# A change to a kernel

A Trainium2 kernel in raw Bass. Each change is traced through the code before it is run; then its result is given, and at the end why.

## The inputs

From the reference program:

~~~python
kernel_name = 'mk_flamingo_gated_d1_seqx_r4_f24a72'
~~~

The reference program's inputs, by name, type and shape:

~~~text
x: float32 [32, 128, 512]
ctx_1024: float32 [32, 128, 256]
fside_BxSx2_0: float32 [32, 128, 2]
g_xattn: float32 [1]
g_ffn: float32 [1]
L0_xattn_Wq: float32 [512, 512]
L0_xattn_Wkv: float32 [256, 1024]
L0_xattn_Wout: float32 [512, 512]
L0_xattn_bout: float32 [512]
L0_ffn_w1: float32 [2048, 512]
L0_ffn_b1: float32 [2048]
L0_ffn_ln_g: float32 [2048]
L0_ffn_ln_b: float32 [2048]
L0_ffn_w2: float32 [512, 2048]
L0_ffn_b2: float32 [512]
~~~

## The kernel

This version passes the check below. Parts that the changes do not touch are left out, as marked.

~~~python
from contextlib import ExitStack
import numpy as np
import concourse.bass as bass
from concourse import mybir
F32 = mybir.dt.float32
F32R = mybir.dt.float32r
BF16 = mybir.dt.bfloat16
F16 = mybir.dt.float16
U32 = mybir.dt.uint32
ALU = mybir.AluOpType
ACT = mybir.ActivationFunctionType
AX_X = mybir.AxisListType.X
AX_XY = mybir.AxisListType.XY
P = 128
# ... lines 15 to 19 left out
F16_BASE = 1536.0
# ... lines 21 to 26 left out
def at_least(eng, sem, value):
    if not (isinstance(value, int) and value <= 0):
        eng.wait_ge(sem, value)
def wait_apart(eng, sem, value, passed):
    eng.wait_ge(sem, value)
    if not isinstance(value, int):
        eng.sem_inc(passed, 1)
class Steps:
    def __init__(self, eng, sem, base):
        self.eng, self.sem, self.count = eng, sem, base
    def then(self, ins, apart=None):
        self.count = self.count + 1
        ins.then_inc(self.sem, 1)
# ... lines 40 to 43 left out
def build(nc, x, ctx_in, pos, g_xattn, g_ffn, Wq, Wkv, Wout, bout, w1, b1, ln_g, ln_b, w2, b2, out):
    NT, S, D = x.shape
    DC = ctx_in.shape[2]
    F = w1.shape[0]
    HD = D // HEADS
    assert S == P and HD == 16 and D == 512
    KD, KC, KF = D // P, DC // P, F // P
    NF = F // 512
    AXES = pos.shape[2]
    HALF = HD // AXES // 2
# ... lines 54 to 57 left out
    with ExitStack() as keep:
        def sb(name, shape, dt=F32):
            return keep.enter_context(nc.sbuf_tensor(name, shape, dt))
        def sem(name):
            return keep.enter_context(nc.semaphore(name))
        identf = sb("identf", [P, P])
        identb = sb("identb", [P, P], BF16)
        identh = sb("identh", [P, P], F16)
# ... lines 66 to 69 left out
        w1T = sb("w1T", [P, KD, F], BF16)
        w2T = sb("w2T", [P, KF, D], BF16)
        Wqh, Wql = sb("Wqh", [P, KD, D], F32R), sb("Wql", [P, KD, D], F32R)
        Wkvh, Wkvl = sb("Wkvh", [P, KC, 2 * D], F32R), sb("Wkvl", [P, KC, 2 * D], F32R)
        Woh, Wol = sb("Woh", [P, KD, D], F32R), sb("Wol", [P, KD, D], F32R)
# ... lines 75 to 87 left out
        with ExitStack() as tmp:
# ... lines 89 to 92 left out
            stage = tb("stage", [P, KF * D])
            tern = tb("tern", [P, KF * D], BF16)
            neg = tb("neg", [P, KF * D], BF16)
# ... lines 96 to 108 left out
            ps_t = [tmp.enter_context(nc.psum_tensor(f"ps_t{n}", [P, 8, P], BF16)) for n in range(4)]
# ... lines 110 to 131 left out
            NB = 4
            groups = [(0, g) for g in range(KF * KD // 8)] + [(1, g) for g in range(KF * KD // 8)]
            with nc.Block() as block:
                @block.sync
                def _(sp):
                    sp.dma_start(stage[:, :].rearrange("p (j d) -> p j d", d=D), w1_v).then_inc(s_stage, 16)
                    for dst, src in ((g_row, ln_g), (b_row, ln_b), (bout_row, bout), (b2_row, b2)):
                        sp.dma_start(dst[:, :], src.partition_broadcast(P)).then_inc(s_small, 16)
                    sp.wait_ge(s_b1z, 1)
                    for n in range(NF):
# ... lines 142 to 150 left out
                    sp.dma_start(stage[:, 0:KD * D].rearrange("p (c n) -> p c n", n=D),
# ... lines 152 to 154 left out
                    sp.dma_start(stage[:, 4096:4096 + KD * D].rearrange("p (c n) -> p c n", n=D),
                                 Wout.rearrange("(c p) n -> p c n", p=P)).then_inc(s_stage, 16)
                @block.gpsimd
                def _(pool):
# ... lines 159 to 166 left out
                def _(dve):
# ... lines 168 to 180 left out
                    dve.wait_ge(s_b1, 16 * NF)
# ... lines 182 to 185 left out
                    step.then(dve.tensor_tensor(b1f[:, :], b1f[:, :], b1h[:, :], ALU.subtract))
# ... lines 187 to 191 left out
                    for j in range(HALF):
                        freq = float(np.float32(ROPE_BASE) ** np.float32(-j / HALF))
                        ins = dve.tensor_scalar(ang[:, :, j::HALF], posT[:, :, :], freq, None, ALU.mult)
                        if j < HALF - 1:
                            ins.then_inc(s_steps, 1)
                            step.count += 1
                    step.then(ins)
                    for shift, dst in ((0.0, red), (float(np.pi / 2), redc)):
# ... lines 200 to 206 left out
                        step.then(dve.tensor_scalar(turn[:, :, :], turn[:, :, :], ROUND, None, ALU.subtract))
                        step.then(dve.scalar_tensor_tensor(dst[:, :, :], turn[:, :, :], -TWO_PI_HI, ang[:, :, :],
                                                           ALU.mult, ALU.add))
                        step.then(dve.scalar_tensor_tensor(dst[:, :, :], turn[:, :, :], -TWO_PI_LO, dst[:, :, :],
                                                           ALU.mult, ALU.add))
                        if shift != 0.0:
                            step.then(dve.tensor_scalar(dst[:, :, :], dst[:, :, :], shift, None, ALU.add))
                        lim = 3.1415925
                        step.then(dve.tensor_scalar(dst[:, :, :], dst[:, :, :], lim, -lim, ALU.min, ALU.max))
                    dve.sem_inc(s_red, 1)
                    def ternary(n):
# ... lines 218 to 224 left out
                        if n:
                            dve.wait_ge(s_wt, KF * KD // 8)
# ... lines 227 to 230 left out
                        step.then(dve.tensor_tensor(tern[:, :], tern[:, :], neg[:, :], ALU.subtract))
# ... lines 232 to 235 left out
                    dve.tensor_reduce(wmax[:, 0:1], stage[:, 0:KD * D], AX_X, ALU.max,
# ... lines 237 to 240 left out
                    for n, (_, hi, lo) in enumerate(mats):
                        dve.wait_ge(s_hi, n + 1)
                        dve.tensor_tensor(lo[:, :, :].rearrange("p c n -> p (c n)"),
                                          stage[:, 2048 * n:2048 * (n + 1)],
                                          hi[:, :, :].rearrange("p c n -> p (c n)").bitcast(F32),
                                          ALU.subtract).then_inc(s_split, 1)
# ... lines 247 to 260 left out
                def _(act):
# ... lines 262 to 268 left out
                    act.activation(b1s[:, :], b1f[:, :], ACT.Copy)
                    for n, (m, g) in enumerate(groups):
                        act.wait_ge(s_wt, n + 1)
                        dst = (w1T[:, g % KD, 1024 * (g // KD):1024 * (g // KD) + 1024] if m == 0
                               else w2T[:, 2 * g:2 * g + 2, :].rearrange("p a n -> p (a n)"))
                        act.activation(dst, ps_t[n % NB][:, :, :].rearrange("p a n -> p (a n)"),
                                       ACT.Copy).then_inc(s_wtc, 1)
                    act.wait_ge(s_stage, 16 * 5)
                    for n, (_, hi, lo) in enumerate(mats):
                        act.activation(hi[:, :, :].rearrange("p c n -> p (c n)"),
                                       stage[:, 2048 * n:2048 * (n + 1)], ACT.Copy).then_inc(s_hi, 1)
                @block.tensor
                def _(pe):
# ... lines 282 to 286 left out
                    for n, (m, g) in enumerate(groups):
# ... lines 288 to 292 left out
                        for b in range(8):
                            if m == 0:
                                blk = tern[:, :].rearrange("p (j d) -> p j d", d=D)[
                                    :, 8 * (g // KD) + b, P * (g % KD):P * (g % KD) + P]
# ... lines 297 to 299 left out
                            ins = pe.transpose(ps_t[n % NB][:, b, :], blk, identb[:, :])
                        ins.then_inc(s_wt, 1)
# ... lines 302 to 310 left out
        xTh, xTl = sb("xTh", [P, KD, P], F32R), sb("xTl", [P, KD, P], F32R)
# ... lines 312 to 315 left out
        halves = [sb(f"halves{n}", [P, HEADS, 4, HD], F16) for n in range(2)]
        LO = (1, 2)
        QT = sb("QT", [P, PAIRS, P], F16)
        KT = sb("KT", [P, PAIRS, P], F16)
# ... lines 320 to 323 left out
        mT = sb("mT", [P, P], BF16)
# ... lines 325 to 328 left out
        aTh, aTl = sb("aTh", [P, KD, P], F32R), sb("aTl", [P, KD, P], F32R)
# ... lines 330 to 335 left out
        r3T = sb("r3T", [P, P], F32R)
        xqT = sb("xqT", [P, KD, P], BF16)
        xb2 = [sb(f"xb2_{n}", [P, D]) for n in range(2)]
        hid = [sb(f"hid{n}", [P, F]) for n in range(2)]
        sc_c = {n: sb(f"scc_{n}", [P, 1]) for n in ("sum", "neg_mu", "var", "rstd", "ms", "rms", "clip", "scale",
                                                "mul", "dq")}
        sums = sb("sums", [P, 4])
        amax3, ssq3 = sb("amax3", [P, 2]), sb("ssq3", [P, 2])
        zqT = sb("zqT", [P, KF, P], BF16)
        y_out = [sb(f"y_out{n}", [P, D]) for n in range(2)]
        bank = [keep.enter_context(nc.psum_tensor(f"bank{n}", [P, 512], F32)) for n in range(8)]
        bS, bO, bR = bank[0:2], bank[2:4], bank[4:8]
# ... lines 348 to 371 left out
        s_vs = sem("s_vs")
# ... lines 373 to 375 left out
        s_mTp = sem("s_mTp")
        s_mT = sem("s_mT")
# ... lines 378 to 385 left out
        s_o = sem("s_o")
        s_x1 = sem("s_x1")
        s_ln2 = sem("s_ln2")
        s_rs2 = sem("s_rs2")
        s_x1n = sem("s_x1n")
# ... lines 391 to 397 stand in the diff
        s_var3 = sem("s_var3")
        s_zg = sem("s_zg")
        s_zs = sem("s_zs")
        s_z = sem("s_z")
        s_amax = sem("s_amax")
        s_ssq = sem("s_ssq")
        s_rs1 = sem("s_rs1")
        s_rstd3, s_rms3 = sem("s_rstd3"), sem("s_rms3")
# ... lines 406 to 412 stand in the diff
        s_hi3 = sem("s_hi3")
        s_dve_passed, s_pool_passed = sem("s_dve_passed"), sem("s_pool_passed")
        STK = 4
        LN_STEPS, TAB_STEPS, NORM_STEPS, RS1_STEPS, RS2_STEPS, Q1_STEPS = 2, 7, 2, 3, 7, 4
        INV_STEPS, RMS3_STEPS, QZ_STEPS = 3, 3, 4
        HF = F // 2
# ... lines 419 to 432 left out
        def loads_done(t, par):
            return 16 * (t // 2 + 1) if isinstance(t, int) else t * 8 + (16 - 8 * par)
        def integers(t, width):
            return t[:, :].bitcast(F16)[:, 0:2 * width:2]
        with nc.Block() as block:
            @block.sync
            def _(sp):
                def body(b, par, on):
                    l, _, _, _, _, e = stages(b)
                    rp = (par + 1) % 2
                    if on[0]:
                        at_least(sp, s_xn, l - 1)
                        at_least(sp, s_xb, l - 1)
                        sp.dma_start(x_in[par][:, :], x[l, :, :]).then_inc(s_x[par], 16)
                        at_least(sp, s_cTp, l - 1)
                        at_least(sp, s_cmax, l - 1)
                        sp.dma_start(c_in[par][:, :], ctx_in[l, :, :]).then_inc(s_c[par], 16)
                    if on[5]:
                        sp.wait_ge(s_out, e + 1)
                        sp.dma_start(out[e, :, :], y_out[rp][:, :]).then_inc(s_store[rp], 16)
# ... lines 453 to 456 left out
            def _(pe):
                def split_terms(dst, hT, lT, Wh, Wl, chunks, cols, signal):
                    terms = [(s, w, c) for s, w in ((hT, Wh), (hT, Wl), (lT, Wh)) for c in range(chunks)]
                    for n, (s, w, c) in enumerate(terms):
                        ins = pe.matmul(dst, s[:, c, :], w[:, c, cols], start=(n == 0),
                                        stop=(n == len(terms) - 1))
                        if n == len(terms) - 1:
                            ins.then_inc(signal, 1)
                        yield
                def some(steps, n):
                    for _ in range(n):
                        if next(steps, 0) == 0:
                            return
                def body(b, par, on):
                    l, r, _, c, d, e = stages(b)
                    rp = (par + 1) % 2
                    ON_L, ON_R, ON_B, ON_C, ON_D, ON_E = on
                    def shifted_chunk(k):
                        if k == 0:
                            pe.wait_ge(s_mT, b + 1)
# ... lines 477 to 479 left out
                        for p in range(4):
                            pair = 4 * (k // 2) + p
                            dst = bS[k % 2][:, P * p:P * p + P]
                            pe.matmul(dst, KT[row:row + 64, pair, :], QT[row:row + 64, pair, :],
                                      start=True, stop=False)
                            ins = pe.matmul(dst, sel[row:row + 64, 4 * k + p:4 * k + p + 1].broadcast_to([64, P]),
                                            mT[row:row + 64, :], start=False, stop=True)
                        ins.then_inc(s_ST, 1)
                    def value_chunk(k):
                        pe.wait_ge(s_exp, b * NCH + k + 1)
                        if k == 0:
                            pe.wait_ge(s_vs, b + 1)
                            at_least(pe, s_x1, b)
                        for p in range(4):
                            head = 8 * (k // 2) + 2 * p + k % 2
                            ins = pe.matmul(bO[k // 4][32 * p:32 * p + 32, P * (k % 4):P * (k % 4) + P],
                                            v_sb[par][:, head, :], probs[k % 2][:, p, :], start=True, stop=True)
                        ins.then_inc(s_PV, 1)
                    def projections():
                        pe.wait_ge(s_xTh, r + 1)
                        pe.wait_ge(s_xTl, r + 1)
                        yield from split_terms(bR[1][:, :], xTh, xTl, Wqh, Wql, KD, slice(0, D), s_q)
# ... lines 502 to 512 stand in the diff
                            pe.transpose(bR[0][:, :].bitcast(F16)[:, P * j:P * j + P],
                                         rows[:, P * j:P * j + P], identh[:, :])
                        pe.wait_ge(s_inv, INV_STEPS * (c + 1))
                        pe.transpose(bR[0][:, 256:256 + P], r3[:, :], identf[:, :]).then_inc(s_xqTp, 1)
# ... lines 517 to 528 stand in the diff
                                ins = pe.matmul(dst[:, :], xqT[:, kc, :], w1T[:, kc, 512 * n:512 * n + 512],
                                                start=False, stop=(kc == KD - 1))
                                if kc == KD - 1:
                                    ins.then_inc(s_h, 1)
                                yield
                    def stack_chunk(n):
# ... lines 535 to 538 left out
                        for m in range(8):
                            pair = 8 * (n % 2) + m
                            src = halves[n // 2][:, 2 * pair:2 * pair + 2, :, :].rearrange("p h s d -> p (h s d)")
                            ins = pe.transpose(bS[n % 2][:, :].bitcast(F16)[:, P * m:P * m + P], src,
                                               identh[:, :])
                        ins.then_inc(s_stk, 1)
                    def score_chunk(k):
# ... lines 546 to 551 left out
                        for p in range(4):
                            pair = 4 * (k // 2) + p
                            ins = pe.matmul(bS[k % 2][:, P * p:P * p + P], QT[row:row + 64, pair, :],
                                            KT[row:row + 64, pair, :], start=True, stop=True)
                        ins.then_inc(s_S, 1)
                    def hidden_rows():
                        pe.wait_ge(s_zq, d + 1)
                        rows = integers(hid[par], F)
                        for half in range(2):
                            if ON_R:
                                pe.wait_ge(s_rope, 2 * r + half + 1)
                            for j in range(8):
                                m = 8 * half + j
# ... lines 565 to 580 stand in the diff
                            yield
                    def out_projection():
                        pe.wait_ge(s_norm, NORM_STEPS * (b + 1))
                        for j in range(KD):
                            ins = pe.transpose(bO[1][:, P * j:P * j + P], attn[:, P * j:P * j + P],
                                               identf[:, :])
                        ins.then_inc(s_aTp, 1)
                        yield
                        pe.wait_ge(s_aTh, b + 1)
# ... lines 590 to 607 stand in the diff
                            for j in range(4):
                                ins = pe.transpose(bO[half][:, P * j:P * j + P],
                                                   oT[:, half, P * j:P * j + P], identf[:, :])
                            ins.then_inc(s_oq, 1)
# ... lines 612 to 638 stand in the diff
                        pe.wait_ge(s_c[par], loads_done(l, par))
# ... lines 640 to 646 stand in the diff
                        ins.then_inc(s_cTp, 1)
                    some(ffn, 99)
                    if ON_R:
                        pe.wait_ge(s_nm, 2 * r + 2)
                        if ON_B:
                            pe.wait_ge(s_aTh, b + 1)
                            pe.wait_ge(s_aTl, b + 1)
                        pe.transpose(bO[1][:, :].bitcast(BF16)[:, 0:P],
                                     nm[:, :, :, :].rearrange("p a b h -> p (a b h)"),
                                     identb[:, :]).then_inc(s_mTp, 1)
                run(pe, body)
            @block.scalar
            def _(act):
# ... lines 660 to 666 stand in the diff
                        act.wait_ge(s_ST, b * NCH + k + 1)
                        at_least(act, s_PV, b * NCH + k - 1)
                        act.activation(probs[k % 2][:, :, :].rearrange("p a n -> p (a n)"), bS[k % 2][:, :],
                                       ACT.Exp, scale=e_scale[par][:, 0:1]).then_inc(s_exp, 1)
                    def values_out(half):
                        act.wait_ge(s_PV, b * NCH + 4 * half + 4)
                        act.activation(oT[:, half, :], bO[half][:, :], ACT.Copy).then_inc(s_oT, 1)
                    def high_half(n):
                        at_least(act, s_zero, 2)
                        act.wait_ge(s_roped, 2 * r + n + 1)
                        act.activation(halves[n][:, :, 0:3:2, :] if n == 0 else halves[n][:, :, 0:2, :],
                                       roped[n][:, :].rearrange("p (h d) -> p h d", d=HD).unsqueeze(2)
                                       .broadcast_to([P, HEADS, 2, HD]), ACT.Copy).then_inc(s_qhi, 1)
                    def stack_out(n):
                        act.wait_ge(s_stk, STK * r + n + 1)
                        act.activation((QT if n < 2 else KT)[:, 0:8, :].rearrange("p c n -> p (c n)"),
# ... lines 683 to 754 stand in the diff
                                       accum_out=sc_c["var"][:, :]).then_inc(s_var3, 1)
                    if ON_R:
                        fetch_table(ACT.Exp)
                    if ON_L:
                        act.wait_ge(s_xTp, l + 1)
                        act.activation(xTh[:, :, :].rearrange("p c n -> p (c n)"), bR[1][:, :],
                                       ACT.Copy).then_inc(s_xTh, 1)
# ... lines 762 to 770 stand in the diff
                for n in range(2):
                    pool.memset(halves[n][:, :, 3, :], 0.0).then_inc(s_zero, 1)
                    pool.memset(v_sb[n][:, :, HD:2 * HD], 1.0).then_inc(s_one, 1)
                def inverse_root(step, dst, src, scale):
                    step.then(pool.tensor_scalar(dst, src, scale, EPS, ALU.mult, ALU.add))
                    step.then(pool.tensor_tensor(dst, dst, neg_half[:, :], ALU.pow))
                def body(b, par, on):
                    l, r, _, c, d, e = stages(b)
                    rp = (par + 1) % 2
                    ON_L, ON_R, ON_B, ON_C, ON_D, ON_E = on
                    def plus_bias(half):
                        cols = slice(HF * half, HF * half + HF)
                        pool.wait_ge(s_zs, d + 1)
                        pool.tensor_tensor(hid[par][:, cols], hid[par][:, cols], b_row[:, cols],
                                           ALU.add).then_inc(s_z, 1)
                    if ON_C:
                        at_least(pool, s_xq, c)
# ... lines 788 to 792 left out
                        at_least(pool, s_aTp, c + 1)
# ... lines 794 to 800 left out
                    if ON_D:
                        pool.wait_ge(s_rstd3, 2 * d + 2)
                        wait_apart(pool, s_zg, d + 1, s_pool_passed)
                        pool.tensor_scalar(hid[par][:, :], hid[par][:, :], sc_c["rstd"][:, 0:1], 1.0, ALU.mult,
                                           ALU.mult).then_inc(s_zs, 1)
                    if ON_R:
# ... lines 807 to 810 left out
                    if ON_C:
# ... lines 812 to 814 left out
                    if ON_D:
                        plus_bias(0)
                    if ON_R:
                        for n in range(2):
                            pool.wait_ge(s_qhi, 2 * r + n + 1)
                            pool.wait_ge(s_roped, 2 * r + n + 1)
                            pool.tensor_tensor(halves[n][:, :, LO[n], :],
                                               roped[n][:, :].rearrange("p (h d) -> p h d", d=HD),
                                               halves[n][:, :, 0, :], ALU.subtract).then_inc(s_qlo, 1)
                    if ON_D:
                        plus_bias(1)
                    if ON_L:
                        at_least(pool, s_xTp, l)
# ... lines 828 to 832 left out
                        wait_apart(pool, s_x[par], loads_done(l, par), s_pool_passed)
                        pool.tensor_scalar(xn[:, :], x_in[par][:, :], neg_mu1[:, 0:1], rs1[:, 0:1], ALU.add,
                                           ALU.mult).then_inc(s_xn, 1)
                    if ON_D:
                        step = Steps(pool, s_rms3, RMS3_STEPS * d)
                        at_least(pool, s_qz, QZ_STEPS * d)
                        pool.wait_ge(s_ssq, 2 * d + 2)
                        step.then(pool.tensor_tensor(sc_c["ms"][:, :], ssq3[:, 0:1], ssq3[:, 1:2], ALU.add),
                                  apart=s_pool_passed)
                        inverse_root(step, sc_c["rms"][:, :], sc_c["ms"][:, :], 1.0 / F)
                    if ON_L:
                        at_least(pool, s_tab, TAB_STEPS * l)
# ... lines 845 to 847 left out
                    if ON_R:
                        pool.wait_ge(s_x[rp], loads_done(r, rp))
                        at_least(pool, s_x1, r - 1)
                        pool.tensor_tensor(xb[rp][:, :], x_in[rp][:, :], bout_row[:, :], ALU.add).then_inc(s_xb, 1)
                    if ON_C:
                        if ON_E:
                            pool.wait_ge(s_out, e + 1)
                        pool.wait_ge(s_x1, c + 1)
                        pool.tensor_tensor(xb2[rp][:, :], x1[:, :], b2_row[:, :], ALU.add).then_inc(s_xb2, 1)
                        pool.wait_ge(s_gelu, c + 1)
                        pool.tensor_tensor(sc_c["neg_mu"][:, :], sc_c["sum"][:, :], neg_inv_f[:, :],
                                           ALU.mult).then_inc(s_mu3, 1)
                        wait_apart(pool, s_var3, c + 1, s_pool_passed)
                        inverse_root(Steps(pool, s_rstd3, 2 * c), sc_c["rstd"][:, :], sc_c["var"][:, :], 1.0 / F)
                run(pool, body)
            @block.vector
            def _(dve):
                def body(b, par, on):
                    l, r, _, c, d, e = stages(b)
                    rp = (par + 1) % 2
                    ON_L, ON_R, ON_B, ON_C, ON_D, ON_E = on
                    def low_part(dst, src_ps, hi, ready, count, signal):
                        dve.wait_ge(ready, count)
                        dve.tensor_tensor(dst[:, :, :].rearrange("p c n -> p (c n)"), src_ps,
                                          hi[:, :, :].rearrange("p c n -> p (c n)").bitcast(F32),
                                          ALU.subtract).then_inc(signal, 1)
                    def rotate(n):
                        src, cs, sn, ready = ((bR[1], cs_q, sn_q, s_q), (bR[2], cs_k, sn_k, s_k))[n]
                        def view(t):
                            return t[:, :].rearrange("p (h f e) -> p h f e", f=NANG, e=2)
                        if n == 0:
                            dve.wait_ge(s_tab, TAB_STEPS * (r + 1))
                            at_least(dve, s_qlo, 2 * r)
                        dve.wait_ge(ready, r + 1)
                        dve.tensor_tensor(view(rope_c[n]), view(src),
                                          cs[:, :].unsqueeze(1).unsqueeze(3).broadcast_to([P, HEADS, NANG, 2]),
                                          ALU.mult)
                        dve.tensor_tensor(view(rope_s[n]), view(src)[:, :, :, ::-1],
                                          sn[:, :, :].unsqueeze(1).broadcast_to([P, HEADS, NANG, 2]),
                                          ALU.mult).then_inc(s_rope, 1)
                    def largest(half):
                        dve.wait_ge(s_z, 2 * d + half + 1)
                        dve.tensor_reduce(amax3[:, half:half + 1], hid[par][:, HF * half:HF * half + HF], AX_X,
                                          ALU.max, apply_absolute_value=True).then_inc(s_amax, 1)
                    def stack_out(n):
# ... lines 893 to 898 stand in the diff
                                          bS[k % 2][:, :].rearrange("p (a n) -> p a n", n=P), AX_X, ALU.max,
                                          negate=True).then_inc(s_max, 1)
                    if ON_D:
# ... lines 902 to 917 stand in the diff
                        dve.wait_ge(s_x1n, c + 1)
                        q1.then(dve.tensor_reduce(sc_b["amax"][:, :], x1n[:, :], AX_X, ALU.max,
                                                  apply_absolute_value=True))
                        dve.wait_ge(s_rs2, RS2_STEPS * (c + 1))
# ... lines 922 to 926 left out
                        dve.tensor_scalar(dq1[rp][:, :], sc_b["clip"][:, :], inv_sw[:, 0:1], 1.0 / QMAX, ALU.mult,
                                          ALU.mult).then_inc(s_inv, 1)
                    if ON_L:
                        ln1 = Steps(dve, s_ln1, l * LN_STEPS)
                        dve.wait_ge(s_x[par], loads_done(l, par))
                        ln1.then(dve.bn_stats(st1[:, :], x_in[par][:, :]), apart=s_dve_passed)
                        dve.bn_aggr(mv1[:, :], st1[:, :]).then_inc(s_ln1, 1)
                    if ON_C:
                        dve.wait_ge(s_inv, INV_STEPS * c + 1)
                        inv.count = INV_STEPS * c + 1
                        inv.then(dve.reciprocal(sc_b["inv_dq"][:, :], dq1[rp][:, :]))
                        r3_v = r3[:, :].rearrange("p (n c) -> p n c", c=32)
                        inv_v = sc_b["inv_dq"][:, :].unsqueeze(1)
                        at_least(dve, s_xqTp, c)
                        dve.tensor_single_scalar(r3_v[:, :, 0:3:2].bitcast(U32),
                                                 inv_v.broadcast_to([P, NF, 2]).bitcast(U32),
                                                 0xFFFFF000, ALU.bitwise_and).then_inc(s_hi3, 1)
                    if ON_L:
                        dve.wait_ge(s_c[par], loads_done(l, par))
                        at_least(dve, s_call, l)
                        dve.tensor_reduce(cmax[:, :], c_in[par][:, :], AX_X, ALU.max,
                                          apply_absolute_value=True).then_inc(s_cmax, 1)
                    if ON_C:
                        dve.wait_ge(s_hi3, c + 1)
                        dve.tensor_tensor(r3_v[:, :, 1], sc_b["inv_dq"][:, :].broadcast_to([P, NF]),
# ... lines 952 to 957 stand in the diff
                        if ON_C:
                            dve.wait_ge(s_xqTp, c + 1)
                        for half in range(2):
                            dve.wait_ge(s_oq, 2 * b + half + 1)
                            ins = dve.reciprocal(rden[:, 16 * half:16 * half + 16],
                                                 bO[half][:, :].rearrange("p (g e) -> p g e", e=32)[:, :, HD])
                        ins.then_inc(s_norm, 1)
                        dve.wait_ge(s_norm, NORM_STEPS * b + 1)
                        for half in range(2):
                            for o in range(2):
                                src = bO[half][:, :].rearrange("p (j o q e) -> p j o q e", j=2, o=2, q=4)[
                                    :, :, o, :, 0:HD]
                                den = rden[:, 16 * half:16 * half + 16].rearrange(
                                    "p (j o q) -> p j o q", j=2, o=2)[:, :, o, :]
                                dst = attn[:, 256 * half:256 * half + 256].rearrange(
                                    "p (j q o d) -> p j q o d", j=2, q=4, o=2)[:, :, :, o, :]
                                ins = dve.tensor_tensor(dst, src, den.unsqueeze(3).broadcast_to([P, 2, 4, HD]),
                                                        ALU.mult)
                        ins.then_inc(s_norm, 1)
                    if ON_R:
                        stack_out(3)
                    if ON_D:
                        largest(1)
                    if ON_R:
                        maximum(0)
                        maximum(1)
                    if ON_D:
# ... lines 985 to 987 left out
                        step.then(dve.tensor_scalar(sc_c["clip"][:, :], amax3[:, 0:1], amax3[:, 1:2],
                                                    sc_c["rms"][:, 0:1], ALU.max, ALU.mult))
                        step.then(dve.tensor_scalar(sc_c["clip"][:, :], sc_c["clip"][:, :], CLIP, None, ALU.max))
                        step.then(dve.reciprocal(sc_c["scale"][:, :], sc_c["clip"][:, :]))
                        step.then(dve.tensor_scalar(sc_c["mul"][:, :], sc_c["scale"][:, :], QMAX,
                                                    sc_c["rms"][:, 0:1], ALU.mult, ALU.mult))
                        dve.tensor_scalar(sc_c["dq"][:, :], sc_c["clip"][:, :], dq2_row[:, 0:1], 1.0 / QMAX,
                                          ALU.mult, ALU.mult).then_inc(s_dq2, 1)
                        dve.wait_ge(s_ssq, 2 * d + 2)
                        dve.tensor_scalar(hid[par][:, :], hid[par][:, :], sc_c["mul"][:, 0:1], ROUND_F16,
                                          ALU.mult, ALU.add).then_inc(s_zq, 1)
                    if ON_R:
                        maximum(2)
                    if ON_B:
                        low_part(aTl, bO[1][:, :], aTh, s_aTh, b + 1, s_aTl)
# ... lines 1003 to 1007 left out
                                                       0x7F800000, ALU.bitwise_and)
                        yield dve.tensor_tensor(cpow[:, :], cpow[:, :], wk_pow[:, :], ALU.mult)
                        yield dve.reciprocal(crec[:, :], cpow[:, :])
                    steps = table_steps() if ON_L else iter(())
# ... lines 1012 to 1017 stand in the diff
                    if ON_L:
                        dve.tensor_tensor(e_scale[par][:, :], cpow[:, :], q_unscale[:, :], ALU.mult).then_inc(s_tab, 1)
                        cos_t, sin_t = cosT[:, l, :], sinT[:, l, :, :]
                        dve.tensor_scalar(cs_q[:, :], cos_t, q_range[:, 0:1], None, ALU.mult)
                        dve.tensor_scalar(sn_q[:, :, :], sin_t, q_range[:, 0:1], None, ALU.mult).then_inc(s_tab, 1)
                    if ON_R:
                        step = Steps(dve, s_nm, 2 * r)
                        twice = neg_max[:, :].unsqueeze(1).broadcast_to([P, 2, HEADS])
                        dve.wait_ge(s_max, NCH * (r + 1))
                        step.then(dve.tensor_copy(nm[:, :, 0, :], twice))
                        dve.tensor_tensor(nm[:, :, 1, :], twice, nm[:, :, 0, :], ALU.subtract).then_inc(s_nm, 1)
                    if ON_L:
# ... lines 1030 to 1035 stand in the diff
                        dve.wait_ge(s_o, b + 1)
                        at_least(dve, s_xb2, b)
                        at_least(dve, s_x1n, b)
                        dve.wait_ge(s_xb, b + 1)
                        dve.scalar_tensor_tensor(x1[:, :], bO[0][:, :], tgate[:, 0:1], xb[par][:, :], ALU.mult,
# ... lines 1041 to 1067 left out
~~~

## The check

Each version is built for the chip and then run in the instruction-level simulator with its race detector on. The run must end, and the outputs must be finite and agree with the reference within bounds. A version can fail by a data race, a semaphore race, a deadlock, NaN or inf, wrong values, a read of memory that it has not written, or a refusal by the build. The simulator fills memory that was never written with NaN and refuses most reads of bytes that still belong to an earlier tile.

## Change 1, to the kernel above

~~~diff
--- before.py
+++ after.py
@@ -391,7 +391,7 @@
         s_q1 = sem("s_q1")
         s_inv = sem("s_inv")
         s_xq = sem("s_xq")
-        s_xqTp, s_xqT = sem("s_xqTp"), sem("s_xqT")
+        s_xqTp, s_xqT, s_r3T = sem("s_xqTp"), sem("s_xqT"), sem("s_r3T")
         s_h = sem("s_h")
         s_silu, s_gelu = sem("s_silu"), sem("s_gelu")
         s_mu3 = sem("s_mu3")
@@ -406,7 +406,8 @@
         s_qz = sem("s_qz")
         s_dq2 = sem("s_dq2")
         s_zq = sem("s_zq")
-        s_zqTp, s_zqT = sem("s_zqTp"), sem("s_zqT")
+        s_zqTp = sem("s_zqTp")
+        s_zqT = [sem("s_zqT0"), sem("s_zqT1")]
         s_y = sem("s_y")
         s_xb2 = sem("s_xb2")
         s_out = sem("s_out")
@@ -502,11 +503,12 @@
                         pe.wait_ge(s_cTh, r + 1)
                         pe.wait_ge(s_cTl, r + 1)
                         yield from split_terms(bR[2][:, :], cTh, cTl, Wkvh, Wkvl, KC, slice(0, D), s_k)
-                        if ON_E:
-                            pe.wait_ge(s_out, e + 1)
+                        at_least(pe, s_silu, c * NF)
                         yield from split_terms(bR[3][:, :], cTh, cTl, Wkvh, Wkvl, KC, slice(D, 2 * D), s_v)
                     def quantised_row():
                         pe.wait_ge(s_xq, c + 1)
+                        if ON_E:
+                            pe.wait_ge(s_out, e + 1)
                         at_least(pe, s_silu, c * NF)
                         rows = integers(x1n, D)
                         for j in range(KD):
@@ -517,12 +519,13 @@
                     def hidden():
                         for n in range(NF):
                             if n == 0:
-                                if ON_R:
-                                    pe.wait_ge(s_vs, r + 1)
-                                pe.wait_ge(s_xqT, 2 * c + 2)
+                                pe.wait_ge(s_xqT, c + 1)
+                                pe.wait_ge(s_r3T, c + 1)
+                            if n == 1 and ON_R:
+                                pe.wait_ge(s_vs, r + 1)
                             if n >= 2:
                                 pe.wait_ge(s_silu, c * NF + n - 1)
-                            dst = bR[3] if n % 2 == 0 else bR[0]
+                            dst = bR[0] if n % 2 == 0 else bR[3]
                             pe.matmul(dst[:, :], r3T[32 * n:32 * n + 3, :], b1s[32 * n:32 * n + 3, :],
                                       start=True, stop=False)
                             for kc in range(KD):
@@ -565,16 +568,16 @@
                                 ins = pe.transpose(bR[1 + half][:, :].bitcast(F16)[:, P * j:P * j + P],
                                                    rows[:, P * m:P * m + P], identh[:, :])
                             ins.then_inc(s_zqTp, 1)
-                    def ffn_out():
-                        if ON_R:
-                            pe.wait_ge(s_vs, r + 1)
-                        if ON_C:
-                            pe.wait_ge(s_silu, NF * c + 3)
-                        at_least(pe, s_out, d)
-                        for m in range(KF):
-                            if m % 8 == 0:
-                                pe.wait_ge(s_zqT, 2 * d + m // 8 + 1)
-                            ins = pe.matmul(bR[3][:, :], zqT[:, m, :], w2T[:, m, :], start=(m == 0),
+                    def ffn_out(half):
+                        if half == 0:
+                            if ON_C:
+                                pe.wait_ge(s_silu, NF * c + 3)
+                            at_least(pe, s_out, d)
+                            pe.wait_ge(s_zqT[0], d + 1)
+                        else:
+                            pe.wait_ge(s_zqT[1], e + 1)
+                        for m in range(8 * half, 8 * half + 8):
+                            ins = pe.matmul(bR[0][:, :], zqT[:, m, :], w2T[:, m, :], start=(m == 0),
                                             stop=(m == KF - 1))
                             if m == KF - 1:
                                 ins.then_inc(s_y, 1)
@@ -590,18 +593,26 @@
                         pe.wait_ge(s_aTl, b + 1)
                         yield from split_terms(bO[0][:, :], aTh, aTl, Woh, Wol, KD, slice(0, D), s_o)
                     proj = projections() if ON_R else iter(())
+                    ffn = ffn_out(1) if ON_E else iter(())
+                    hid_steps = hidden() if ON_C else iter(())
                     for k in range(NCH + 1):
                         if ON_B and k < NCH:
                             shifted_chunk(k)
-                        some(proj, 5)
+                        some(proj, (6, 6, 3, 3, 0, 2, 4, 0, 0)[k])
+                        some(ffn, (0, 0, 1, 2, 5, 0, 0, 0, 0)[k])
+                        if ON_C and k == 6:
+                            quantised_row()
                         if ON_B and k:
                             value_chunk(k - 1)
-                        if ON_C and k == 6:
-                            quantised_row()
+                        if k == 7:
+                            some(hid_steps, 4)
                     some(proj, 99)
+                    some(ffn, 99)
+                    some(hid_steps, 2)
                     if ON_R:
                         stack_chunk(0)
                         stack_chunk(1)
+                    some(hid_steps, 2)
                     if ON_B:
                         for half in range(2):
                             pe.wait_ge(s_oT, 2 * b + half + 1)
@@ -612,27 +623,24 @@
                     if ON_R:
                         stack_chunk(2)
                         stack_chunk(3)
-                    hid_steps = hidden() if ON_C else iter(())
                     outp = out_projection() if ON_B else iter(())
-                    ffn = ffn_out() if ON_D else iter(())
+                    ffn = ffn_out(0) if ON_D else iter(())
                     for k in range(NCH):
                         if ON_R:
                             score_chunk(k)
-                        if k < 4:
-                            some(hid_steps, 4)
+                        some(hid_steps, 4)
                         if k >= 1:
-                            some(outp, (0, 1, 2, 2, 3, 3, 3, 0)[k])
-                        if k == 3 and ON_D:
+                            some(outp, (0, 1, 0, 3, 3, 3, 3, 0)[k])
+                        if k == 5 and ON_D:
                             hidden_rows()
-                        if k >= 4:
-                            some(ffn, (3, 4, 4, 3)[k - 4])
+                    some(hid_steps, 99)
                     some(outp, 99)
                     if ON_L:
                         pe.wait_ge(s_xn, l + 1)
                         if ON_R:
                             pe.wait_ge(s_rope, 2 * r + 1)
                         if ON_D:
-                            pe.wait_ge(s_zqT, 2 * d + 1)
+                            pe.wait_ge(s_zqT[0], d + 1)
                         for j in range(KD):
                             ins = pe.transpose(bR[1][:, P * j:P * j + P], xn[:, P * j:P * j + P], identf[:, :])
                         ins.then_inc(s_xTp, 1)
@@ -640,7 +648,7 @@
                         if ON_R:
                             pe.wait_ge(s_rope, 2 * r + 2)
                         if ON_D:
-                            pe.wait_ge(s_zqT, 2 * d + 2)
+                            pe.wait_ge(s_zqT[1], d + 1)
                         for j in range(KC):
                             ins = pe.transpose(bR[2][:, P * j:P * j + P], c_in[par][:, P * j:P * j + P],
                                                identf[:, :])
@@ -660,7 +668,7 @@
                 def body(b, par, on):
                     l, r, _, c, d, e = stages(b)
                     rp = (par + 1) % 2
-                    ON_L, ON_R, ON_B, ON_C, ON_D, _ = on
+                    ON_L, ON_R, ON_B, ON_C, ON_D, ON_E = on
                     def fetch_table(func):
                         act.activation(table_probe[:, :], neg_half[:, :], func)
                     def exponential(k):
@@ -683,72 +691,67 @@
                                        bS[0][:, :].bitcast(F16), ACT.Copy).then_inc(s_stc[0], 1)
                     def squares(half):
                         act.wait_ge(s_z, 2 * d + half + 1)
-                        at_least(act, s_zqTp, 2 * d)
-                        act.activation(hid[rp][:, HF * half:HF * half + HF], hid[par][:, HF * half:HF * half + HF],
+                        if ON_E:
+                            act.wait_ge(s_y, e + 1)
+                        act.activation(zqT[:, 8 * half:8 * half + 8, :].rearrange("p c n -> p (c n)"),
+                                       hid[par][:, HF * half:HF * half + HF],
                                        ACT.Square, accum_out=ssq3[:, half:half + 1]).then_inc(s_ssq, 1)
                     def silu(n):
                         act.wait_ge(s_h, c * NF + n + 1)
-                        if ON_D:
-                            act.wait_ge(s_ssq, 2 * d + 2)
-                        act.activation(hid[rp][:, 512 * n:512 * n + 512], (bR[3] if n % 2 == 0 else bR[0])[:, :],
+                        at_least(act, s_zqTp, 2 * (c - 1) if isinstance(c, int) else c * 2 - 2)
+                        act.activation(hid[rp][:, 512 * n:512 * n + 512], (bR[0] if n % 2 == 0 else bR[3])[:, :],
                                        ACT.Silu, scale=dq1[rp][:, 0:1]).then_inc(s_silu, 1)
-                    def rows_out(half):
-                        act.wait_ge(s_zqTp, 2 * d + half + 1)
-                        act.activation(zqT[:, 8 * half:8 * half + 8, :].rearrange("p c n -> p (c n)"),
-                                       bR[1 + half][:, :].bitcast(F16), ACT.Copy,
-                                       bias=-F16_BASE).then_inc(s_zqT, 1)
                     if ON_B:
                         for k in range(5):
                             exponential(k)
                     if ON_R:
                         high_half(0)
+                    if ON_B:
+                        exponential(5)
+                    if ON_R:
+                        high_half(1)
+                    if ON_B:
+                        values_out(0)
+                        exponential(6)
+                    if ON_R:
                         act.wait_ge(s_v, r + 1)
                         at_least(act, s_one, 2)
                         act.activation(v_sb[rp][:, :, 0:HD], bR[3][:, :].rearrange("p (h d) -> p h d", d=HD),
                                        ACT.Copy).then_inc(s_vs, 1)
-                        high_half(1)
                     if ON_B:
-                        exponential(5)
-                        values_out(0)
-                        exponential(6)
+                        exponential(7)
+                    if ON_C:
+                        fetch_table(ACT.Silu)
+                    if ON_B:
+                        values_out(1)
+                    if ON_R:
+                        stack_out(0)
+                    if ON_C:
+                        silu(0)
                     if ON_D:
                         squares(0)
-                    if ON_B:
-                        exponential(7)
-                    if ON_C:
-                        act.wait_ge(s_xqTp, c + 1)
-                        act.activation(xqT[:, :, :].rearrange("p c n -> p (c n)"),
-                                       bR[0][:, :].bitcast(F16)[:, 0:KD * P], ACT.Copy,
-                                       bias=-F16_BASE).then_inc(s_xqT, 1)
-                        act.activation(r3T[:, :], bR[0][:, 256:256 + P], ACT.Copy).then_inc(s_xqT, 1)
-                    if ON_B:
-                        values_out(1)
-                    if ON_R:
-                        stack_out(0)
+                    if ON_R:
+                        stack_out(2)
+                    if ON_C:
+                        silu(1)
                     if ON_D:
                         squares(1)
-                    if ON_R:
-                        stack_out(2)
-                    if ON_C:
-                        fetch_table(ACT.Silu)
+                    if ON_C:
+                        silu(2)
                     if ON_B:
                         act.wait_ge(s_aTp, b + 1)
                         act.activation(aTh[:, :, :].rearrange("p c n -> p (c n)"), bO[1][:, :],
                                        ACT.Copy).then_inc(s_aTh, 1)
                     if ON_C:
-                        silu(0)
-                        silu(1)
-                        silu(2)
-                    if ON_D:
-                        rows_out(0)
-                    if ON_C:
                         silu(3)
-                    if ON_D:
-                        rows_out(1)
-                    if ON_C:
                         act.wait_ge(s_silu, NF * (c + 1))
                         act.activation(hid[rp][:, :], hid[rp][:, :], ACT.Gelu,
                                        accum_out=sc_c["sum"][:, :]).then_inc(s_gelu, 1)
+                    if ON_D:
+                        act.wait_ge(s_zqTp, 2 * d + 1)
+                        act.activation(zqT[:, 0:8, :].rearrange("p c n -> p (c n)"),
+                                       bR[1][:, :].bitcast(F16), ACT.Copy, bias=-F16_BASE).then_inc(s_zqT[0], 1)
+                    if ON_C:
                         act.wait_ge(s_mu3, c + 1)
                         at_least(act, s_zqTp, 2 * c)
                         act.activation(hid[par][:, :], hid[rp][:, :], ACT.Square, bias=sc_c["neg_mu"][:, 0:1],
@@ -762,9 +765,6 @@
                         act.wait_ge(s_cTp, l + 1)
                         act.activation(cTh[:, :, :].rearrange("p c n -> p (c n)"), bR[2][:, 0:KC * P],
                                        ACT.Copy).then_inc(s_cTh, 1)
-                    if ON_R:
-                        act.wait_ge(s_mTp, r + 1)
-                        act.activation(mT[:, :], bO[1][:, :].bitcast(BF16)[:, 0:P], ACT.Copy).then_inc(s_mT, 1)
                 run(act, body)
             @block.gpsimd
             def _(pool):
@@ -893,6 +893,11 @@
                         dve.wait_ge(s_stk, STK * r + n + 1)
                         dve.tensor_copy((QT if n < 2 else KT)[:, 8:16, :].rearrange("p c n -> p (c n)"),
                                         bS[1][:, :].bitcast(F16)).then_inc(s_stc[1], 1)
+                    def rows_out():
+                        dve.wait_ge(s_ssq, 2 * d + 2)
+                        dve.wait_ge(s_zqTp, 2 * d + 2)
+                        dve.tensor_scalar(zqT[:, 8:16, :].rearrange("p c n -> p (c n)"), bR[2][:, :].bitcast(F16),
+                                          F16_BASE, None, ALU.subtract).then_inc(s_zqT[1], 1)
                     def maximum(k):
                         dve.wait_ge(s_S, r * NCH + k + 1)
                         dve.tensor_reduce(neg_max[:, 4 * k:4 * k + 4],
@@ -902,16 +907,16 @@
                         dve.wait_ge(s_var3, d + 1)
                         dve.scalar_tensor_tensor(hid[par][:, :], hid[par][:, :], sc_c["neg_mu"][:, 0:1],
                                                  g_row[:, :], ALU.add, ALU.mult).then_inc(s_zg, 1)
+                    if ON_R:
+                        rotate(0)
+                        rotate(1)
                     if ON_E:
                         dve.wait_ge(s_dq2, e + 1)
                         dve.wait_ge(s_y, e + 1)
                         dve.wait_ge(s_xb2, e + 1)
                         at_least(dve, s_store[rp], 16 * (e // 2) if isinstance(e, int) else e * 8 - 8 * rp)
-                        dve.scalar_tensor_tensor(y_out[rp][:, :], bR[3][:, :], sc_c["dq"][:, 0:1],
+                        dve.scalar_tensor_tensor(y_out[rp][:, :], bR[0][:, :], sc_c["dq"][:, 0:1],
                                                  xb2[rp][:, :], ALU.mult, ALU.add).then_inc(s_out, 1)
-                    if ON_R:
-                        rotate(0)
-                        rotate(1)
                     if ON_C:
                         q1 = Steps(dve, s_q1, Q1_STEPS * c)
                         inv = Steps(dve, s_inv, INV_STEPS * c)
@@ -952,6 +957,12 @@
                                           r3_v[:, :, 0], ALU.subtract).then_inc(s_inv, 1)
                     if ON_D:
                         largest(0)
+                    if ON_C:
+                        dve.wait_ge(s_xqTp, c + 1)
+                        dve.tensor_scalar(xqT[:, :, :].rearrange("p c n -> p (c n)"),
+                                          bR[0][:, :].bitcast(F16)[:, 0:KD * P], F16_BASE, None,
+                                          ALU.subtract).then_inc(s_xqT, 1)
+                        dve.tensor_copy(r3T[:, :], bR[0][:, 256:256 + P]).then_inc(s_r3T, 1)
                     if ON_R:
                         stack_out(1)
                     if ON_B:
@@ -1012,6 +1023,8 @@
                     for k in range(3, NCH):
                         if ON_R:
                             maximum(k)
+                        if k == 6 and ON_D:
+                            rows_out()
                         ins = next(steps, None)
                         if ins is not None:
                             tab.then(ins)
@@ -1030,6 +1043,10 @@
                         dve.tensor_scalar(cs_k[:, :], cos_t, crec[:, 0:1], RANGE, ALU.mult, ALU.mult)
                         dve.tensor_scalar(sn_k[:, :, :], sin_t, crec[:, 0:1], RANGE, ALU.mult,
                                           ALU.mult).then_inc(s_tab, 1)
+                    if ON_R:
+                        dve.wait_ge(s_mTp, r + 1)
+                        dve.tensor_copy(mT[:, :], bO[1][:, :].bitcast(BF16)[:, 0:P]).then_inc(s_mT, 1)
+                    if ON_L:
                         low_part(xTl, bR[1][:, :], xTh, s_xTh, l + 1, s_xTl)
                         low_part(cTl, bR[2][:, 0:KC * P], cTh, s_cTh, l + 1, s_cTl)
                     if ON_B:
~~~

### Trace

1. The hunks, in order.
   - Semaphores: `s_r3T` is new, and `s_zqT` becomes a pair.
   - PE `projections`: the v projection (`bR[3]`) drops the `s_out` wait and takes `s_silu >= c*NF`. `quantised_row` (`bR[0]`) takes the `s_out` wait.
   - PE `hidden`: even n goes to `bR[0]`, odd n to `bR[3]`, with waits on `s_xqT`, `s_r3T`, `s_vs`.
   - PE `ffn_out(half)`: output moves to `bR[0]`, split over two trips.
   - PE schedule tuples change; the L transposes use `s_zqT[0]` and `s_zqT[1]`.
   - ACT: `squares` writes into `zqT`, `silu` waits on `s_zqTp`, the order changes, and the xqT, r3T and mT copies and half of rows_out leave.
   - DVE: gains `rows_out`, the xqT/r3T copies and the mT copy; `y_out` moves after `rotate`.

2. Stage numbers. `rp`/`par` use and the counts fit l=b+2, r=b+1, c=b-1, d=b-2, e=b-3; the definition of `stages` is left out. The e of one trip is the d of the trip before.

3. Step counts. `mats` slices `stage` by 2048 per matrix, so KC*1024=2048 and KC=2. Projections yield 12+6+6=24, and (6,6,3,3,0,2,4,0,0) sums to 24. `s_q` comes at k=1, `s_k` at k=3 (18 steps), `s_v` at k=6. ffn 0+0+1+2+5=8, so `s_y` fires at k=4. Out projection 1+12=13, which the tuple also sums to. `hidden` has 16: 4 at k=7, then 2+2, then 4+4.

4. Does anything touch `bR[0]` while the ffn sum is half done? Half 0 (m=0..7, start at m=0) ends trip b, half 1 runs at k=2..4 of trip b+1. In between PE writes `bO[1]`, `bR[1..3]` and `bS`. The next `bR[0]` writer is `quantised_row`, which has `pe.wait_ge(s_out, e + 1)`, and DVE raises `s_out` from the `y_out` read. Half 0 itself waits `s_silu >= NF*c+3`, which covers silu(2), the last reader of `bR[0]`, and `s_out >= d`. The sum is undisturbed.

5. `hidden` hazards. n=0 overwrites the transposes in `bR[0]`; both DVE readers are waited on (`s_xqT`, `s_r3T`, c+1 each). n=1 writes `bR[3]` after `s_vs >= r+1`. n=2 waits `s_silu >= 4c+1` (silu(0), `bR[0]`); n=3 waits `4c+2` (silu(1), `bR[3]`). v into `bR[3]` waits silu(3) of c-1. In warm-up with c<0 that wait vanishes: at b=0 v of r=1 starts at k=5, after `value_chunk(0)` waited `s_vs >= 1`. Ordered there too.

6. Who writes xqT and r3T over old reads? DVE waits `s_xqTp >= c+1`, raised by a PE transpose issued after the previous hidden matmuls; the Trainium skill's tensor-engine page says matmuls start and complete in program order, so the old reads are finished. Operands: fp16 PSUM in, BF16 out, and fp32 PSUM to F32R in SBUF. DVE may read PSUM in any dtype and the outputs are in SBUF. Subtracting F16_BASE equals the old bias.

7. `zqT` as scratch for `squares`: could PE still be reading it? Both halves are read by the ffn of e, and `act.wait_ge(s_y, e + 1)` follows its last matmul. With E off and D on there has been no earlier ffn. Half 1 is then rewritten by DVE after `s_ssq >= 2d+2`; half 0 by ACT after `s_zqTp >= 2d+1`, which descends from `s_zq`, which waited `s_ssq >= 2d+2`. The accumulator is still the F32 `ssq3`; squares in BF16 stay in range.

8. `silu` lost its `s_ssq` wait. `hid[rp]` was previously d' = b-3; its last PE read brings `s_zqTp` to 2(b-3)+2 = 2(b-2) = 2(c-1), exactly the new value (c=0 gives -2, skipped; a register gives `c * 2 - 2`). The earlier ACT `Square` scratch into that buffer raised `s_var3`; DVE's first op waits `s_var3 >= d+1`, then writes xqT, which gates PE and `s_h`. That write is ordered as well.

9. `bR[1]`/`bR[2]`. `hidden_rows` writes them after `s_rope`; ACT reads `bR[1]`, DVE reads `bR[2]`. The L transposes wait `s_zqT[0]` and `s_zqT[1]` at d+1. In the tail, with L and R off, the next `hidden_rows` comes after `ffn_out(0)` of d-1 waited `s_zqT[0]`, and after this trip's `ffn_out(1)` waited `s_zqT[1] >= e+1`. Each semaphore has one incrementing engine, so the split also keeps counts unambiguous.

10. mT on DVE. The transpose into `bO[1]` waits `s_aTh` and `s_aTl`; DVE copies, and `shifted_chunk(0)` waits `s_mT` before any later `bO[1]` use. The old mT was read by PE matmuls issued before the transpose. BF16 PSUM to BF16 SBUF is a plain copy.

11. Deadlock, first half of a middle trip. DVE: `rotate(1)` needs k=3, `y_out` needs `s_y` at k=4, then q1 and r3. PE reaches k=4 with exponentials up to 3, which precede `high_half(0)` on ACT. At k=6 PE blocks in `quantised_row` on pool/DVE work (`s_xq`, `s_inv`, `s_out`); none of it needs exp(5). `s_v` has fired before that block, so ACT's v copy between exp(6) and exp(7) cannot hold up `value_chunk(7)`. At k=7 hidden needs DVE `largest(0)`, which needs pool `plus_bias(0)`; pool reaches it without PE progress beyond k=4. No cycle in the printed lines.

12. Second half. silu(0) follows stack_out(0); squares(0) has `s_z`; stack_out(2) needs `stack_chunk(2)`, which PE reaches once `s_oT` and n=1's `s_vs` are met. silu(1) then has `s_h`; squares(1) feeds `s_rms3` and `s_zq`. aTh follows silu(2), whose n=2 runs at k=0, and `s_aTp` comes at k=1. At k=3 PE waits aTl; DVE gets there after `maximum(2)`, already issued. `hidden_rows` at k=5 needs `s_zq`, produced before `maximum(2)`. DVE `rows_out` after `maximum(6)` needs `s_zqTp` from k=5 and score 6. ACT reaches `s_zqT[0]` after gelu, whose silu(3) comes from k=1. Then xTp, cTp, ffn half 0, mTp; DVE's mT copy precedes `low_part(xTl)`, but mTp does not need xTl. It drains.

13. Do the left-out waits at 477-479, 535-538, 546-551, 788-800 matter? Their text cannot be checked; the names split or moved (`s_zqT`, `s_xqT`) keep one count per tile. A leftover `s_zqT` use there would break, but all its old uses appear in the diff.

14. Forecast: a pass. The riskiest new access is the squares' scratch write into `zqT`, which PE reads across a trip boundary; `act.wait_ge(s_y, e + 1)` closes it. The next is `bR[0]` with its half-finished sum, closed by `pe.wait_ge(s_out, e + 1)` in `quantised_row`. Residual risk lies in unseen lines.

Verdict before the run: it passes the check (chance of passing: 86 in 100).

### Result

The version passed the check.

## Why change 1 passed

A near version failed with a data race:

~~~text
PsumBankConflict: PSUM bank conflict (core 0): Activation READ(bank4) and the earlier DVE READ(bank4) both use PSUM bank 4, partitions 0-31, and nothing orders them: the earlier instruction is DVE instruction #160 and engine Activation is only synchronized with DVE instructions through #159.
Prior Instruction I-4999 : DVE TensorScalarPtr wait:S[s_xqTp]>=1 out=[dt.bfloat16@xqT_set:[[512, 128], [1, 512]]] in=[dt.float16@bank4_set:[[1024, 128], [1, 512]], 1536] op0=AluOpType.subtract reverse0=False op1=AluOpType.bypass reverse1=False apply_transpose=False is_tensor_scalar_addr=False is_scalar_tensor_tensor=False is_tensor_tensor_scan=False negate_second_output=False  update:S[s_xqT]++1
[cut]
~~~

From that version to this one:

~~~diff
--- before.py
+++ after.py
@@ -722,6 +722,4 @@
                         exponential(7)
                     if ON_C:
-                        act.wait_ge(s_xqTp, c + 1)
-                        act.activation(r3T[:, :], bR[0][:, 256:256 + P], ACT.Copy).then_inc(s_r3T, 1)
                         fetch_table(ACT.Silu)
                     if ON_B:
@@ -965,4 +963,5 @@
                                           bR[0][:, :].bitcast(F16)[:, 0:KD * P], F16_BASE, None,
                                           ALU.subtract).then_inc(s_xqT, 1)
+                        dve.tensor_copy(r3T[:, :], bR[0][:, 256:256 + P]).then_inc(s_r3T, 1)
                     if ON_R:
                         stack_out(1)
@@ -1025,4 +1024,6 @@
                         if ON_R:
                             maximum(k)
+                        if k == 6 and ON_D:
+                            rows_out()
                         ins = next(steps, None)
                         if ins is not None:
@@ -1039,6 +1040,4 @@
                         step.then(dve.tensor_copy(nm[:, :, 0, :], twice))
                         dve.tensor_tensor(nm[:, :, 1, :], twice, nm[:, :, 0, :], ALU.subtract).then_inc(s_nm, 1)
-                    if ON_D:
-                        rows_out()
                     if ON_L:
                         dve.tensor_scalar(cs_k[:, :], cos_t, crec[:, 0:1], RANGE, ALU.mult, ALU.mult)
~~~

The place most likely to break is `bR[0]`, which `bR = bank[4:8]` makes bank 4. After the `s_xqTp` transposes two copies read it: xqT takes fp16 columns 0 to 511 (fp32 columns 0 to 255), and r3T takes `bR[0][:, 256:256 + P]`. The columns are disjoint, but the bank is shared.

In the near version ACT did the r3T copy with only `act.wait_ge(s_xqTp, c + 1)`, while DVE did the xqT copy behind the same semaphore. Neither waited for the other. The message names the DVE xqT copy and an Activation read of bank 4 with nothing ordering them; the Activation read is not printed, but the r3T copy is ACT's only read of `bR[0]` there that does not wait on `s_h`, which follows `s_xqT`.

The rule is in the message and in the Trainium skill's PSUM page: two engines on one bank and quadrant with nothing ordering them can collide, even read against read and, by the page, at disjoint columns.

This version puts `dve.tensor_copy(r3T[:, :], bR[0][:, 256:256 + P])` on DVE, so one engine reads both parts. ACT's next read of `bR[0]`, `silu(0)`, waits `s_h`, whose matmul follows `pe.wait_ge(s_xqT, c + 1)` and `pe.wait_ge(s_r3T, c + 1)`. Before change 1 both copies stood on ACT.

On a chip. No chip run of this version is shown, and a pass in the simulator leaves that open.

The trace in hindsight. Steps 5 and 6 decide it: both copies are on DVE and PE waits for both before the next writer. Neither tests two engines reading one bank, so the risk shown by the near run is closed only in passing; step 14 ranks `zqT` scratch first.

Step 4 is false in its list, "PE writes `bO[1]`, `bR[1..3]` and `bS`". The v projection starts at k=5, after half 1 ends at k=4, so `bR[3]` is not written there; `value_chunk(0)` to `value_chunk(2)` write `bO[0]`. `bR[0]` stays untouched, so its conclusion stands.

Steps 2, 11 and 13 rest partly on left-out lines: `stages`, Pool's work before `plus_bias(0)`, and unseen semaphore uses. The pass settles these doubts for the simulator only.

To carry over. When copies out of one PSUM bank and quadrant are divided between ACT and DVE, check that a wait orders the two readers, even for reads of disjoint columns; a shared wait on the producer does not.
